# A change to a kernel

A Trainium2 kernel in raw Bass. Each change is traced through the code before it is run; then its result is given, and at the end why.

## The inputs

From the reference program:

~~~python
kernel_name = 'mk_cond_resid_d2_seqx_r8_0d1b16'
~~~

The reference program's inputs, by name, type and shape:

~~~text
x: float32 [8, 128, 512]
itok_Bx16_0_63: int32 [8, 16]
itok_B_207_1644: int32 [8]
itok_B_0_7: int32 [8]
L0_cond_Wq: float32 [4096, 512]
L0_cond_Wk: float32 [1024, 512]
L0_cond_Wv: float32 [1024, 512]
L0_cond_Wo: float32 [512, 4096]
L0_cond_q_norm_w: float32 [128]
L0_cond_k_norm_w: float32 [128]
L0_cond_k_cache: float32 [64, 32, 8, 128]
L0_cond_v_cache: float32 [64, 32, 8, 128]
L1_cond_W: float32 [512, 512]
L1_cond_Wr: float32 [8, 512]
L1_cond_A: float32 [8, 16, 512]
L1_cond_B: float32 [8, 512, 16]
~~~

## The kernel

This version passes the check below. Parts that the changes do not touch are left out, as marked.

~~~python
from contextlib import ExitStack
import numpy as np
import concourse.bass as bass
from concourse import mybir
F32 = mybir.dt.float32
F32R = mybir.dt.float32r
BF16 = mybir.dt.bfloat16
I32 = mybir.dt.int32
U32 = mybir.dt.uint32
ALU = mybir.AluOpType
ACT = mybir.ActivationFunctionType
AX_X = mybir.AxisListType.X
P = 128
B = 8
S = 128
HID = 512
D = 128
HALF = D // 2
HK = 8
REP = 4
PAGES, PSIZE, NPP = 64, 32, 16
L = PSIZE * NPP
KEYS = L + S
KT = KEYS // P
CT = L // P
KH = KEYS // 2
KC = HID // P
QW = REP * D
WW = QW + 2 * D
NH = REP + 1
G = HK * B
E, R = 8, 16
ER = E * R
WL = HID + ER + E
WLH = WL // 2
HB = B // 2
SCALE = 1.0 / float(np.sqrt(D))
NORM_EPS = 1e-6
MASKED = -1e30
LANG_BIAS = 5.0
LORA_SCALING = 32.0 / 16.0
THETA = 10000.0
C_INVF = 0
C_IDENT = C_INVF + HALF
C_EXPERT = C_IDENT + P
C_ROW = C_EXPERT + E
C_SLOT = C_ROW + 1
C_END = C_SLOT + 1
I_BLOCK = 0
I_LEN = I_BLOCK + B * CT
I_LANG = I_LEN + B
I_END = I_LANG + B
TWO_PI = 2.0 * np.pi
TWO_PI_A = 6.28125
TWO_PI_B = float(np.float32(int((TWO_PI - TWO_PI_A) * 2**20) / 2**20))
TWO_PI_C = float(np.float32(TWO_PI - TWO_PI_A - TWO_PI_B))
PI_BELOW = 3.1415925
UNITS = ["O", "T0", "Q", "T1", "Y", "T2", "QT", "KTC", "KV", "KTN", "T3", "TN"]
NU = len(UNITS)
NBANK = 4
TURN_X = {(6, "Q"): 0, (6, "KV"): 1, (7, "Q"): 2, (7, "QT"): 3, (7, "KTC"): 4, (7, "KTN"): 5, (7, "KV"): 6}
def attention_lora(nc, xT, x, wqkv, wo, kv, normw, kpos, consts, ints, w1, wB, out):
    with ExitStack() as ctx:
        def sb(name, shape, dt=F32):
            return ctx.enter_context(nc.sbuf_tensor(name, shape, dt))
        def sem(name):
            return ctx.enter_context(nc.semaphore(name))
# ... lines 68 to 70 left out
        wo_raw = sb("wo_raw", [P, REP * HID])
        wo_hi, wo_lo = sb("wo_hi", [P, REP * HID], F32R), sb("wo_lo", [P, REP * HID], F32R)
# ... lines 73 to 116 left out
        ident = cst[:, C_IDENT:C_IDENT + P]
        wh = w_hi[:].rearrange("p (k n) -> p k n", k=KC)
        wl = w_lo[:].rearrange("p (k n) -> p k n", k=KC)
        wrw = w_raw[:].rearrange("p (k n) -> p k n", k=KC)
        ps_s = ctx.enter_context(nc.psum_tensor("ps_s", [P, 2, 2, 512], F32))
        ps_w = ctx.enter_context(nc.psum_tensor("ps_w", [P, NBANK, 512], F32))
        s_ints, s_cst, s_tables = sem("ints_landed"), sem("consts_landed"), sem("norms_and_key_numbers_landed")
        s_xt = [sem(f"x_transposed{n}_landed") for n in range(3)]
        s_y, s_out = [sem("x_first_half_landed"), sem("x_second_half_landed")], sem("out_stored")
        s_w0 = [sem(f"first_wqkv{k}_landed") for k in range(KC)]
        s_wraw, s_woraw = sem("wqkv_landed"), sem("wo_landed")
        s_kv = [sem("kv0_landed"), sem("kv1_landed")]
        pe_q, pe_kv, pe_qt, pe_ktc, pe_ktn = sem("pe_q"), sem("pe_kv"), sem("pe_qt"), sem("pe_ktc"), sem("pe_ktn")
        pe_s, pe_t, pe_tn, pe_o, pe_y = sem("pe_s"), sem("pe_t"), sem("pe_tn"), sem("pe_o"), sem("pe_y")
        pe_xt, pe_ar, pe_ht, pe_out = sem("pe_xt"), sem("pe_ar"), sem("pe_ht"), sem("pe_out")
        a_xhi, a_whi, a_wohi = sem("a_xhi"), sem("a_whi"), sem("a_wohi")
        a_sincos, a_exp, a_q, a_kv, a_sq = sem("a_sincos"), sem("a_exp"), sem("a_q"), sem("a_kv"), sem("a_sq")
        a_qt, a_ktc, a_ktn, a_pt, a_norm, a_o = sem("a_qt"), sem("a_ktc"), sem("a_ktn"), sem("a_pt"), sem("a_norm"), sem("a_o")
        a_vhi, a_table, a_h, a_ge, a_ht = sem("a_vhi"), sem("a_table"), sem("a_h"), sem("a_ge"), sem("a_ht")
        d_tab, d_xlo, d_wlo, d_wolo, d_rows = sem("d_tab"), sem("d_xlo"), sem("d_wlo"), sem("d_wolo"), sem("d_rows")
        d_mask, d_bias, d_ang, d_ss, d_u, d_m2 = sem("d_mask"), sem("d_bias"), sem("d_ang"), sem("d_ss"), sem("d_u"), sem("d_m2")
        d_qt, d_ktc, d_ktn, d_max, d_pt = sem("d_qt"), sem("d_ktc"), sem("d_ktn"), sem("d_max"), sem("d_pt")
        d_recip, d_olo, d_y = sem("d_recip"), sem("d_olo"), sem("d_y")
        d_base, d_gate, d_lg, d_gd, d_hg, d_ht, d_fin = sem("d_base"), sem("d_gate"), sem("d_lg"), sem("d_gd"), sem("d_hg"), sem("d_ht"), sem("d_fin")
        d_mark, p_mark = sem("d_mark"), sem("p_mark")
        p_init, p_ms, p_rstd, p_wr, p_m1, p_rot = sem("p_init"), sem("p_ms"), sem("p_rstd"), sem("p_wr"), sem("p_m1"), sem("p_rot")
        p_v, p_rows = sem("p_v"), sem("p_rows")
        def has(i, off):
            return not isinstance(i, int) or 0 <= i + off < G
        def wait(eng, s, i, off, per=1, nth=None):
            add = off * per + (per if nth is None else nth)
            if isinstance(i, int):
                if i + off >= 0:
                    eng.wait_ge(s, i * per + add)
            else:
                eng.wait_ge(s, (i if per == 1 else i * per) + add)
        def carry(eng, i, mark):
            if not isinstance(i, int):
                eng.sem_inc(mark, 1)
        def wait_kv(eng, i, off):
            eng.wait_ge(s_kv[off % 2], i * 32 + 64 * (off // 2 + 1))
        def bank(unit):
            return ps_w[:, UNITS.index(unit) % NBANK, :]
        FREES = {"O": (d_olo, 1, 1, -1), "T0": (d_pt, 5, 1, 0), "Q": (a_q, 1, 1, 2), "T1": (d_pt, 5, 2, 0),
                 "QT": (d_qt, 1, 1, 1), "KTC": (d_ktc, 1, 1, 1), "KTN": (d_ktn, 1, 1, 1), "Y": (d_y, 1, 1, -1),
                 "T2": (d_pt, 5, 3, 0), "KV": (a_kv, 1, 1, 2), "T3": (d_pt, 5, 4, 0), "TN": (d_pt, 5, 5, 0)}
        def first_keys(i, b):
            return isinstance(i, int) and i == 0 and b == -1
        def first_steps_x(i, b):
            if not (isinstance(i, int) and i == 0 and -1 <= b <= 3):
                return ()
            return (2, 3) if b < 0 else (b + 4,)
        def turned(i, b, unit):
            return TURN_X.get((b, unit)) if isinstance(i, int) and i == G - B else None
        def wait_bank(pe, i, b, unit):
            n = UNITS.index(unit)
            while True:
                n -= NBANK
                if n < 0:
                    n, b = n + NU, b - 1
                if b < -2:
                    return
                s, per, nth, off = FREES[UNITS[n]]
                if turned(i, b, UNITS[n]) is not None:
                    pe.wait_ge(d_xlo, B + turned(i, b, UNITS[n]) + 1)
                    return
                if has(i, b + off):
                    wait(pe, s, i, b + off, per, nth)
                    return
        def next_split(i, k):
            return (i >> 3) * SPLITS + (SPLITS + k + 1)
        SPLITS = KC + 2
        def three_passes(out_ap, pairs, start=True, stop=True, before=None):
            n = len(pairs)
            last = None
            for k, (a_hi, a_lo, b_hi, b_lo) in enumerate(pairs):
                if before is not None:
                    before(k)
                nc.tensor.matmul(out_ap, a_hi, b_hi, start=start and k == 0, stop=False)
                nc.tensor.matmul(out_ap, a_hi, b_lo, start=False, stop=False)
                last = nc.tensor.matmul(out_ap, a_lo, b_hi, start=False, stop=stop and k == n - 1)
            return last
        def last_step(i, b):
            return isinstance(i, int) and i == G - B and b == B
        def base_banks(b):
            return [(ps_s[:, b % 2, 1, 0:HID - WLH], slice(WLH, HID)), (ps_s[:, b % 2, 0, 0:WLH], slice(0, WLH))]
        def expert_bank(b):
            return ps_s[:, b % 2, 1, HID - WLH:WLH]
        def result_bank(b):
            if b == B - 1:
                return ps_s[:, 1, 0, :]
            return ps_w[:, 2 + b % 2, :] if b % 4 < 2 else ps_s[:, 0, b % 2, :]
        kpos_stage = raw[:, 1, 0:KEYS]
        def xt_stage(half, c0, c1):
            return y[:, half * HB:(half + 1) * HB, :].rearrange("p b h -> p (b h)").rearrange(
                "p (k n) -> p k n", k=KC)[:, :, c0 * S:c1 * S]
        hflat = ps[:].rearrange("p h k -> p (h k)")
        block = ctx.enter_context(nc.Block())
        @block.sync
        def _(sp):
            def x_transposed(n, half, c0, c1):
                sp.dma_start(xt_stage(half, c0, c1), xT[half].rearrange("p (k n) -> p k n", k=KC)[:, :, c0 * S:c1 * S]
                             ).then_inc(s_xt[n], 16)
            sp.dma_start(cin[:], ints[:, :]).then_inc(s_ints, 16)
            sp.dma_start(cst[:], consts[:, :]).then_inc(s_cst, 16)
            x_transposed(0, 0, 0, 2)
            for k in range(KC):
                sp.dma_start(wrw[:, k, :], wqkv[0].rearrange("p (k n) -> p k n", k=KC)[:, k, :]).then_inc(s_w0[k], 16)
            sp.dma_start(kpos_stage, kpos[:, :]).then_inc(s_tables, 16)
            sp.dma_start(nw[:].rearrange("p h d -> p (h d)"), normw[:, :]).then_inc(s_tables, 16)
            x_transposed(1, 0, 2, 4)
            x_transposed(2, 1, 0, 4)
            sp.dma_start(wo_raw[:], wo[0]).then_inc(s_woraw, 16)
            for half in range(2):
                sp.wait_ge(d_xlo, (half + 1) * HB)
                sp.dma_start(y[:, half * HB:(half + 1) * HB, :], x[half * HB:(half + 1) * HB].rearrange("b s h -> s b h")
                             ).then_inc(s_y[half], 16)
            def next_weights(h):
                sp.wait_ge(d_wlo, h * SPLITS)
                sp.dma_start(w_raw[:], wqkv[h]).then_inc(s_wraw, 16)
                sp.wait_ge(d_wolo, h * 4)
                sp.dma_start(wo_raw[:], wo[h]).then_inc(s_woraw, 16)
            for h in range(1, HK):
                next_weights(h)
            sp.wait_ge(d_wlo, HK * SPLITS)
            sp.dma_start(w_raw[:, 0:KC * WL], w1[:, :]).then_inc(s_wraw, 16)
            sp.wait_ge(d_wolo, HK * 4)
            sp.dma_start(wo_raw[:, 0:HID], wB[:, :]).then_inc(s_woraw, 16)
            for b in range(B):
                sp.wait_ge(d_fin, b + 1)
                sp.dma_start(out[b], y[:, b, :]).then_inc(s_out, 16)
            sp.wait_ge(s_out, 16 * B)
        @block.gpsimd
        def _(pool):
            nc.gpsimd.memset(mhalf[:], -0.5).then_inc(p_init, 1)
            nc.gpsimd.memset(top[:], 0.0).then_inc(p_init, 1)
            def gather(b):
                pool.wait_ge(d_rows, 1)
                nc.gpsimd.tensor_scalar(rows[:, b % B, :], rows[:, b % B, :], float(PAGES * PSIZE), None,
                                        ALU.add).then_inc(p_rows, 1)
            def gather_dma(i, b):
                wait(pool, p_rows, i, b)
                wait(pool, pe_ktc, i, b - 2)
                wait(pool, p_v, i, b - 2, 2)
                carry(pool, i, p_mark)
                for t in range(CT):
                    pool.indirect_dma_start(kv_raw[:, b % 2, t, :], None, kv[:, :],
                                            bass.IndirectOffsetOnAxis(rows[:, b % B, t:t + 1], 0)
                                            ).then_inc(s_kv[b % 2], 16)
            def step(i, b):
                g1 = b + 1
                if has(i, g1):
                    wait(pool, d_ss, i, g1)
                    carry(pool, i, p_mark)
                    nc.gpsimd.tensor_scalar(meansq[:], sumsq[:], 1.0 / D, NORM_EPS, ALU.mult, ALU.add).then_inc(p_ms, 1)
                    wait(pool, p_ms, i, g1)
                    nc.gpsimd.tensor_tensor(rstd[:], meansq[:], mhalf[:], ALU.pow).then_inc(p_rstd, 1)
                    wait(pool, p_rstd, i, g1)
                    wait(pool, d_u, i, g1 - 1)
                    nc.gpsimd.tensor_tensor(wr[:], nw[:], rstd[:].unsqueeze(2).to_broadcast([P, NH, D]),
                                            ALU.mult).then_inc(p_wr, 1)
                    wait(pool, d_u, i, g1)
                    wait(pool, pe_ktn, i, g1 - 1)
                    if first_keys(i, b):
                        pool.wait_ge(a_sincos, 2)
                    nc.gpsimd.tensor_tensor(rot[:].rearrange("p h (t d) -> p (h t) d", t=2),
                                            u[:].rearrange("p h (t d) -> p (h t) d", t=2),
                                            cos[:, g1 % B, :].unsqueeze(1).to_broadcast([P, 2 * NH, HALF]),
                                            ALU.mult).then_inc(p_m1, 1)
                    wait(pool, p_m1, i, g1)
                    wait(pool, d_m2, i, g1)
                    for a, c in ((0, HALF), (HALF, 0)):
                        nc.gpsimd.tensor_tensor(rot[:, :, a:a + HALF], rot[:, :, a:a + HALF],
                                                m2[:, :, c:c + HALF], ALU.add).then_inc(p_rot, 1)
                if has(i, b):
                    cached, new = kv_raw[:, b % 2, :, D:2 * D], raw[:, b % 2, QW + D:WW]
                    wait(pool, a_vhi, i, b, 2)
                    nc.gpsimd.tensor_tensor(v_lo[:, 0:CT, :], cached, v_hi[:, 0:CT, :].bitcast(F32), ALU.subtract).then_inc(p_v, 1)
                    nc.gpsimd.tensor_tensor(v_lo[:, CT, :], new, v_hi[:, CT, :].bitcast(F32), ALU.subtract).then_inc(p_v, 1)
                    if has(i, b + 2):
                        gather(b + 2)
                        gather_dma(i, b + 2)
            pool.wait_ge(d_rows, 1)
            for b in range(2):
                gather(b)
            for b in range(2):
                gather_dma(0, b)
            pool.wait_ge(s_tables, 32)
            pool.wait_ge(p_init, 2)
            for b in range(-2, B):
                step(0, b)
            for i in range(B, G - B, B):
# ... lines 309 to 313 left out
        def _(act):
            def split_w(k0, k1, c0, c1):
                nc.scalar.activation(wh[:, k0:k1, c0:c1], wrw[:, k0:k1, c0:c1], ACT.Copy).then_inc(a_whi, 1)
            def split_wo(h):
                c = slice(h * HID, (h + 1) * HID)
                nc.scalar.activation(wo_hi[:, c], wo_raw[:, c], ACT.Copy).then_inc(a_wohi, 1)
            def split_x(b):
                half, c = b // HB, b % HB
                if b == 0 or b == 2 or b == HB:
                    act.wait_ge(s_xt[(b > 0) + (b > 2)], 16)
                nc.scalar.activation(xt_hi[:, :, b * S:(b + 1) * S], xt_stage(half, c, c + 1), ACT.Copy).then_inc(a_xhi, 1)
            def expert_products(b):
                act.wait_ge(pe_ar, b + 1)
                act.wait_ge(d_lg, b + 1)
                if b < B - 1:
                    act.wait_ge(d_base, 2 * b + 1)
                nc.scalar.activation(hflat[:, b * ER:(b + 1) * ER], expert_bank(b)[:, 0:ER], ACT.Copy).then_inc(a_h, 1)
            def sines():
                act.wait_ge(d_ang, 1)
                ang = ps[:, 0, 0:B * HALF].rearrange("p (b d) -> p b d", b=B)
                absang = ps[:, 1, 0:B * HALF].rearrange("p (b d) -> p b d", b=B)
                nc.scalar.activation(sin[:, :, 0:HALF], ang, ACT.Sin).then_inc(a_sincos, 1)
                nc.scalar.activation(cos[:], absang, ACT.Sin, bias=halfpi[:, 0:1], scale=-1.0).then_inc(a_sincos, 1)
                act.wait_ge(a_table, 1)
                nc.scalar.activation(unused[:], mhalf[:, 0:1], ACT.Exp).then_inc(a_table, 1)
            def turn_x(i, b, unit):
                c = turned(i, b, unit)
                if c is not None:
                    act.wait_ge(pe_xt, c + 1)
                    nc.scalar.activation(xt_hi[:, :, c * S:(c + 1) * S], bank(unit).rearrange("p (k s) -> p k s", k=KC),
                                         ACT.Copy).then_inc(a_xhi, 1)
            def step(i, b):
                g1, g2 = b + 1, b + 2
                last_head = isinstance(i, int) and i == G - B
                def exps(h):
                    wait(act, d_max, i, b, 4, h + 1)
                    nc.scalar.activation(ps[:, h, :], ps[:, h, :], ACT.Exp, bias=negmax[:, b % 2, h:h + 1], scale=-1.0,
                                         accum_out=rowsum[:, b % 2, h:h + 1]).then_inc(a_exp, 1)
                def norm(h):
                    wait(act, d_recip, i, b, 4, h + 1)
                    nc.scalar.activation(ps[:, h, :], ps[:, h, :], ACT.Copy, scale=recip[:, b % 2, h:h + 1]).then_inc(a_norm, 1)
                def probs(h):
                    wait(act, pe_t, i, b, 4, h + 1)
                    nc.scalar.activation(pt_hi[:, 0:CT, h, :], bank(f"T{h}").rearrange("p (t q) -> p t q", t=CT),
                                         ACT.Copy).then_inc(a_pt, 1)
                def cached_keys():
                    wait(act, pe_ktc, i, g1)
                    nc.scalar.activation(kt_hi[:, 0:L], bank("KTC"), ACT.Copy).then_inc(a_ktc, 1)
                def query_weights(k):
                    if has(i, B):
                        if k == 0:
                            wait(act, pe_q, i, B - 1)
                            act.wait_ge(s_wraw, i * 2 + 16)
                        split_w(k, k + 1, 0, QW)
                def second_layer_weights(k):
                    if last_head:
                        if k == 0:
                            wait(act, pe_kv, i, B - 1)
                            act.wait_ge(s_wraw, 16 * HK)
                        nc.scalar.activation(w_hi[:, k * WL:(k + 1) * WL], w_raw[:, k * WL:(k + 1) * WL], ACT.Copy).then_inc(a_whi, 1)
                def output_weights(h):
                    if h == 0:
                        wait(act, pe_y, i, -1)
                        act.wait_ge(s_woraw, i * 2 + 16)
                    split_wo(h)
                if has(i, g1):
                    wait(act, pe_kv, i, g1)
                    wait(act, p_v, i, g1 - 2, 2)
                    nc.scalar.activation(raw[:, g1 % 2, QW:WW], bank("KV")[:, 0:2 * D], ACT.Copy).then_inc(a_kv, 1)
                    wait(act, a_kv, i, g1)
                    wait(act, a_q, i, g1)
                    wait(act, d_m2, i, g1 - 1)
                    wait(act, p_m1, i, g1 - 1)
                    nc.scalar.activation(u[:].rearrange("p h d -> p (h d)"), raw[:, g1 % 2, 0:QW + D], ACT.Square).then_inc(a_sq, 1)
                if first_keys(i, b):
                    sines()
# ... lines 390 to 410 left out
                if last_step(i, b):
                    act.wait_ge(pe_s, 4 * G)
                    act.wait_ge(s_woraw, 16 * (HK + 1))
                    nc.scalar.activation(kt_hi[:, 0:HID], wo_raw[:, 0:HID], ACT.Copy).then_inc(a_wohi, 1)
                    expert_products(1)
                    expert_products(2)
                if has(i, b):
# ... lines 418 to 421 left out
                    nc.scalar.activation(v_hi[:, 0:CT, :], kv_raw[:, b % 2, :, D:2 * D], ACT.Copy).then_inc(a_vhi, 1)
                    nc.scalar.activation(v_hi[:, CT, :], raw[:, b % 2, QW + D:WW], ACT.Copy).then_inc(a_vhi, 1)
                    exps(2)
                    norm(2)
                if has(i, g2):
                    wait(act, pe_q, i, g2)
                    wait(act, d_u, i, g2 - 2)
                    if isinstance(i, int) and i == 0 and g2 == 1:
                        act.wait_ge(d_mask, B)
                    nc.scalar.activation(raw[:, g2 % 2, 0:QW], bank("Q"), ACT.Copy).then_inc(a_q, 1)
                turn_x(i, b, "Q")
                if b == 1:
# ... lines 434 to 481 left out
            for k in range(KC):
                act.wait_ge(s_w0[k], 16)
                split_w(k, k + 1, 0, QW)
            split_w(0, KC // 2, QW, WW)
            split_w(KC // 2, KC, QW, WW)
            for b in range(-2, B):
                step(0, b)
# ... lines 489 to 493 left out
            def second_expert(c):
                act.wait_ge(d_gd, c + 1)
                nc.scalar.activation(ge[:, c * HB:(c + 1) * HB], gd[:, c * HB:(c + 1) * HB], ACT.Exp).then_inc(a_ge, 1)
            def gated(c):
                act.wait_ge(pe_ht, c + 1)
                nc.scalar.activation(pt_hi[:, c, :, :].rearrange("p h q -> p (h q)"), ps_w[:, c, :], ACT.Copy).then_inc(a_ht, 1)
# ... lines 500 to 508 left out
                expert_products(b)
            second_expert(1)
            gated(1)
        @block.vector
        def _(dve):
            def low(out_ap, full, hi):
                return nc.vector.tensor_tensor(out_ap, full, hi.bitcast(F32), ALU.subtract)
            def split_w(k0, k1, c0, c1):
                low(wl[:, k0:k1, c0:c1], wrw[:, k0:k1, c0:c1], wh[:, k0:k1, c0:c1]).then_inc(d_wlo, 1)
            def split_wo(i, h):
                dve.wait_ge(a_wohi, (i >> 1) + (h + 1))
                c = slice(h * HID, (h + 1) * HID)
                low(wo_lo[:, c], wo_raw[:, c], wo_hi[:, c]).then_inc(d_wolo, 1)
            def split_x(b):
                half, c = b // HB, b % HB
                dve.wait_ge(a_xhi, b + 1)
                low(xt_lo[:, :, b * S:(b + 1) * S], xt_stage(half, c, c + 1), xt_hi[:, :, b * S:(b + 1) * S]).then_inc(d_xlo, 1)
            def masks(b0, b1):
                for b in range(b0, b1):
                    nc.vector.tensor_scalar(mask[:, b, :], kpos_stage, lenf[:, b:b + 1], MASKED, ALU.is_ge,
                                            ALU.mult).then_inc(d_mask, 1)
            def biases():
                for b in range(B):
                    nc.vector.tensor_scalar(lang_bias[:, b, :], cst[:, C_EXPERT:C_ROW], langf[:, b:b + 1], LANG_BIAS,
                                            ALU.is_equal, ALU.mult).then_inc(d_bias, 1)
            def biased(b):
                dve.wait_ge(pe_ar, b + 1)
                nc.vector.tensor_tensor(logits[:, b, :], expert_bank(b)[:, ER:ER + E], lang_bias[:, b, :],
                                        ALU.add).then_inc(d_lg, 1)
            def add_base(b):
                for product, cols in base_banks(b):
                    nc.vector.tensor_tensor(y[:, b, cols], product, y[:, b, cols], ALU.add).then_inc(d_base, 1)
            def turn_x(i, b, unit):
                c = turned(i, b, unit)
                if c is not None:
                    dve.wait_ge(a_xhi, B + c + 1)
                    low(xt_lo[:, :, c * S:(c + 1) * S], bank(unit).rearrange("p (k s) -> p k s", k=KC),
                        xt_hi[:, :, c * S:(c + 1) * S]).then_inc(d_xlo, 1)
            def step(i, b):
                g1 = b + 1
                last_head = isinstance(i, int) and i == G - B
                def halves(keys):
                    return keys.rearrange("p (c k) -> p c k", c=2)
                def rowmax(h):
                    wait(dve, pe_s, i, b, 4, h + 1)
                    wait(dve, pe_tn, i, b - 1)
                    carry(dve, i, d_mark)
                    nc.vector.tensor_tensor_reduce(out=halves(ps[:, h, :]), in0=ps_s[:, h % 2, :, 0:KH], in1=halves(mask[:, b % B, :]),
                                                   scale=-SCALE, scalar=3.0e38, op0=ALU.add, op1=ALU.min,
                                                   accum_out=negmax[:, b % 2, h:h + 1]).then_inc(d_max, 1)
                def over_sum(h):
                    wait(dve, a_exp, i, b, 4, h + 1)
                    wait(dve, a_norm, i, b - 2, 4)
                    nc.vector.reciprocal(recip[:, b % 2, h:h + 1], rowsum[:, b % 2, h:h + 1]).then_inc(d_recip, 1)
                def probs(h):
                    wait(dve, a_pt, i, b, 5, h + 1)
                    low(pt_lo[:, 0:CT, h, :], bank(f"T{h}").rearrange("p (t q) -> p t q", t=CT),
                        pt_hi[:, 0:CT, h, :]).then_inc(d_pt, 1)
                def cached_keys():
                    wait(dve, a_ktc, i, g1)
                    low(kt_lo[:, 0:L], bank("KTC"), kt_hi[:, 0:L]).then_inc(d_ktc, 1)
                def query_weights(k):
                    if has(i, B):
                        dve.wait_ge(a_whi, next_split(i, k))
                        split_w(k, k + 1, 0, QW)
                def key_value_weights(c):
                    if has(i, B):
                        dve.wait_ge(a_whi, next_split(i, KC + c))
                        split_w(c * KC // 2, (c + 1) * KC // 2, QW, WW)
                def second_layer_weights(k):
                    if last_head:
                        dve.wait_ge(a_whi, SPLITS * HK + k + 1)
                        c = slice(k * WL, (k + 1) * WL)
                        low(w_lo[:, c], w_raw[:, c], w_hi[:, c]).then_inc(d_wlo, 1)
                if isinstance(i, int) and i == 0 and b == 0:
                    dve.wait_ge(d_mask, B)
                if has(i, b):
                    rowmax(0)
# ... lines 587 to 591 left out
                    nc.vector.tensor_reduce(sumsq[:], u[:], AX_X, ALU.add).then_inc(d_ss, 1)
                if first_keys(i, b):
                    dve.wait_ge(s_tables, 32)
                    masks(0, B - 2)
                    dve.wait_ge(a_sincos, 2)
                    nc.vector.tensor_scalar(sin[:, :, HALF:D], sin[:, :, 0:HALF], -1.0, None, ALU.mult).then_inc(d_tab, 1)
                    dve.wait_ge(d_tab, 1)
                if b == B - 1:
                    second_layer_weights(2)
                if b == 1:
                    split_wo(i, 2)
                if b == B - 2:
                    query_weights(3)
                    second_layer_weights(0)
                if has(i, b):
                    over_sum(1)
                if b == B - 2:
                    key_value_weights(0)
                if last_step(i, b):
                    dve.wait_ge(d_bias, B)
                    biased(0)
                    add_base(0)
                if has(i, b - 1):
                    wait(dve, a_o, i, b - 1)
                    low(o_lo[:], bank("O"), o_hi[:]).then_inc(d_olo, 1)
                if last_step(i, b):
                    dve.wait_ge(a_wohi, 4 * HK + 1)
                    low(kt_lo[:, 0:HID], wo_raw[:, 0:HID], kt_hi[:, 0:HID]).then_inc(d_wolo, 1)
                    for c in (1, 2):
                        biased(c)
# ... lines 622 to 624 left out
                if has(i, g1):
                    wait(dve, p_wr, i, g1)
                    wait(dve, d_ss, i, g1)
                    nc.vector.tensor_tensor(u[:].rearrange("p h d -> p (h d)"), raw[:, g1 % 2, 0:QW + D],
                                            wr[:].rearrange("p h d -> p (h d)"), ALU.mult).then_inc(d_u, 1)
                if has(i, b):
# ... lines 631 to 633 left out
                    wait(dve, p_rot, i, g1 - 1, 2)
                    nc.vector.tensor_tensor(m2[:], u[:], sin[:, g1 % B, :].unsqueeze(1).to_broadcast([P, NH, D]),
                                            ALU.mult).then_inc(d_m2, 1)
                if first_keys(i, b):
                    masks(B - 2, B)
                    biases()
                if has(i, b):
                    rowmax(3)
                    probs(0)
                if b == 1:
                    split_wo(i, 3)
                if b == B - 3:
                    query_weights(0)
                if b == B - 2:
                    key_value_weights(1)
                turn_x(i, b, "Q")
                if b == B - 1:
                    second_layer_weights(3)
                if b >= 0:
                    for c in first_steps_x(i, b):
                        split_x(c)
                if has(i, b):
                    probs(1)
                    over_sum(3)
# ... lines 658 to 665 left out
                if first_keys(i, b):
                    cached_keys()
                if has(i, g1):
                    wait(dve, a_qt, i, g1)
                    low(qt_lo[:], bank("QT"), qt_hi[:]).then_inc(d_qt, 1)
                    if not first_keys(i, b):
                        cached_keys()
                    wait(dve, a_ktn, i, g1)
                    low(kt_lo[:, L:KEYS], bank("KTN")[:, 0:S], kt_hi[:, L:KEYS]).then_inc(d_ktn, 1)
                if b == 0:
                    split_wo(i, 0)
                if b == B - 3:
                    query_weights(1)
                for unit in ("QT", "KTC", "KV", "KTN"):
                    turn_x(i, b, unit)
                if has(i, b):
                    probs(3)
                    wait(dve, a_pt, i, b, 5)
                    low(pt_lo[:, CT, :, :].rearrange("p h q -> p (h q)"), bank("TN"),
                        pt_hi[:, CT, :, :].rearrange("p h q -> p (h q)")).then_inc(d_pt, 1)
                if b == 0:
                    split_wo(i, 1)
                if b == B - 3:
                    query_weights(2)
                if first_keys(i, b):
                    for c in first_steps_x(i, b):
                        split_x(c)
                if b == B - 2:
                    second_layer_weights(1)
            n_tab = [0]
            def tab(ins):
                ins.then_inc(d_gate, 1)
                n_tab[0] += 1
                dve.wait_ge(d_gate, n_tab[0])
# ... lines 700 to 714 left out
            tab(nc.vector.tensor_copy(turns, whole))
            def query_weights(k):
                dve.wait_ge(a_whi, k + 1)
                split_w(k, k + 1, 0, QW)
            split_x(0)
            split_x(1)
            for k in range(KC):
                query_weights(k)
            for c in range(2):
                dve.wait_ge(a_whi, KC + c + 1)
                split_w(c * KC // 2, (c + 1) * KC // 2, QW, WW)
            for part in (TWO_PI_A, TWO_PI_B, TWO_PI_C):
                tab(nc.vector.scalar_tensor_tensor(out=ang, in0=turns, scalar=-part, in1=ang, op0=ALU.mult, op1=ALU.add))
# ... lines 728 to 737 left out
            def largest(b):
                dve.wait_ge(d_lg, b + 1)
                nc.vector.max(out=top[:, b, 0:8], in_=logits[:, b, :]).then_inc(d_gate, 1)
                n_tab[0] += 1
            def gates(c):
                half = slice(c * HB, (c + 1) * HB)
                batches = range(c * HB, (c + 1) * HB)
                def first_index(n, values):
                    for b in batches:
                        nc.vector.max_index(out=topi[:, n, b, :], in_max=top[:, b, n:n + 8], in_values=values[:, b, :]).then_inc(d_gate, 1)
                    n_tab[0] += HB
                    dve.wait_ge(d_gate, n_tab[0])
                    tab(nc.vector.tensor_copy(topf[:, n, half].unsqueeze(2), topi[:, n, half, 0:1]))
                    tab(nc.vector.tensor_tensor(gate[:, n, half, :], cst[:, C_EXPERT:C_ROW].unsqueeze(1).to_broadcast([P, HB, E]),
                                                topf[:, n, half].unsqueeze(2).to_broadcast([P, HB, E]), ALU.is_equal))
                dve.wait_ge(d_gate, n_tab[0])
                nc.vector.tensor_tensor(gd[:, half].unsqueeze(2), top[:, half, 1:2], top[:, half, 0:1], ALU.subtract).then_inc(d_gd, 1)
                first_index(0, logits)
                tab(nc.vector.scalar_tensor_tensor(out=others[:, half, :], in0=gate[:, 0, half, :], scalar=MASKED, in1=logits[:, half, :],
# ... lines 757 to 771 left out
            def gated(c):
                dve.wait_ge(a_ht, c + 1)
                low(pt_lo[:, c, :, :].rearrange("p h q -> p (h q)"), ps_w[:, c, :],
                    pt_hi[:, c, :, :].rearrange("p h q -> p (h q)")).then_inc(d_ht, 1)
            def add_experts(b):
                dve.wait_ge(pe_out, b + 1)
                nc.vector.tensor_tensor(y[:, b, :], result_bank(b), y[:, b, :], ALU.add).then_inc(d_fin, 1)
# ... lines 779 to 802 left out
        def _(pe):
            def turn_x(i, b, unit):
                c = turned(i, b, unit)
                if c is None:
                    return
                wait(pe, d_y, i, c)
                wait_bank(pe, i, b, unit)
                for k in range(KC):
                    last = nc.tensor.transpose(bank(unit)[:, k * S:(k + 1) * S], y[:, c, k * P:(k + 1) * P], ident)
                last.then_inc(pe_xt, 1)
            w1h = w_hi[:, 0:KC * WL].rearrange("p (k n) -> p k n", k=KC)
            w1l = w_lo[:, 0:KC * WL].rearrange("p (k n) -> p k n", k=KC)
            def x_tiles(b, c0, c1):
                return [(xt_hi[:, k, b * S:(b + 1) * S], xt_lo[:, k, b * S:(b + 1) * S], w1h[:, k, c0:c1], w1l[:, k, c0:c1])
                        for k in range(KC)]
            def free_second_layer(b):
                pe.wait_ge(d_xlo, B + b + 1)
                if b < 2:
                    pe.wait_ge(d_max, 4 * G - 1 + b)
                else:
                    pe.wait_ge(a_h, b - 1)
                    pe.wait_ge(d_base, 2 * (b - 1))
            def second_layer(b):
                if b == 0:
                    pe.wait_ge(d_wlo, SPLITS * HK + KC)
                free_second_layer(b)
                for k, (a_hi, a_lo, b_hi, b_lo) in enumerate(x_tiles(b, 0, WL)):
                    for n, (a, w) in enumerate(((a_hi, b_hi), (a_hi, b_lo), (a_lo, b_hi))):
                        for half in range(2):
                            last = nc.tensor.matmul(ps_s[:, b % 2, half, 0:WLH], a, w[:, half * WLH:(half + 1) * WLH],
                                                    start=k == 0 and n == 0, stop=k == KC - 1 and n == 2)
                last.then_inc(pe_ar, 1)
            def step(i, b):
                g1, g2 = b + 1, b + 2
                tok = slice(g2 % B * S, (g2 % B + 1) * S)
                def scores(h):
                    if h == 0:
# ... lines 840 to 842 left out
                    if h >= 2:
                        wait(pe, d_max, i, b, 4, h - 1)
                    else:
                        wait(pe, d_max, i, b - 1, 4, h + 3)
                    qh, ql = qt_hi[:, h * S:(h + 1) * S], qt_lo[:, h * S:(h + 1) * S]
# ... lines 848 to 852 left out
                def turn_cached_keys():
                    wait_kv(pe, i, g1)
                    wait_bank(pe, i, b, "KTC")
                    for t in range(CT):
                        last = nc.tensor.transpose(bank("KTC")[:, t * P:(t + 1) * P], kv_raw[:, g1 % 2, t, 0:D], ident)
                    last.then_inc(pe_ktc, 1)
                def project_keys_values():
                    if b == -2:
                        pe.wait_ge(d_wlo, SPLITS)
                    if g2 == B:
                        pe.wait_ge(d_wlo, next_split(i, SPLITS - 1))
                    wait_bank(pe, i, b, "KV")
                    three_passes(bank("KV")[:, 0:2 * D], [(xt_hi[:, k, tok], xt_lo[:, k, tok], wh[:, k, QW:WW], wl[:, k, QW:WW])
                                                          for k in range(KC)]).then_inc(pe_kv, 1)
                def turn_probs(h):
                    wait(pe, a_norm, i, b, 4, h + 1)
                    wait_bank(pe, i, b, f"T{h}")
                    for t in range(CT):
                        last = nc.tensor.transpose(bank(f"T{h}")[:, t * S:(t + 1) * S], ps[:, h, t * P:(t + 1) * P], ident)
                    last.then_inc(pe_t, 1)
# ... lines 873 to 890 left out
                    turn_probs(0)
                if has(i, g2):
                    if isinstance(i, int) and i == 0:
                        pe.wait_ge(d_xlo, min(g2, B - 1) + 1)
                    wait_bank(pe, i, b, "Q")
                    def weights_split(k):
                        if b == -2:
                            pe.wait_ge(d_wlo, k + 1)
                        if g2 == B:
                            pe.wait_ge(d_wlo, next_split(i, k))
                    three_passes(bank("Q"), [(xt_hi[:, k, tok], xt_lo[:, k, tok], wh[:, k, 0:QW], wl[:, k, 0:QW])
                                             for k in range(KC)], before=weights_split).then_inc(pe_q, 1)
                turn_x(i, b, "Q")
                if has(i, b):
                    scores(3)
                    turn_probs(1)
                if has(i, b - 1):
                    wait(pe, d_olo, i, b - 1)
                    wait_bank(pe, i, b, "Y")
                    def output_weights_split(h):
                        if (b - 1) % B == 0:
                            pe.wait_ge(d_wolo, (i >> 1) + (h + 1))
                    three_passes(bank("Y"), [(o_hi[:, h * S:(h + 1) * S], o_lo[:, h * S:(h + 1) * S],
                                              wo_hi[:, h * HID:(h + 1) * HID], wo_lo[:, h * HID:(h + 1) * HID])
                                             for h in range(REP)], before=output_weights_split).then_inc(pe_y, 1)
                if has(i, b):
                    turn_probs(2)
                if first_keys(i, b):
                    project_keys_values()
                    turn_cached_keys()
                if has(i, g1):
# ... lines 922 to 959 left out
            def turn_gated(c):
                pe.wait_ge(d_hg, c + 1)
                for j in range(HB):
                    b = c * HB + j
                    last = nc.tensor.transpose(ps_w[:, c, j * S:(j + 1) * S], hflat[:, b * ER:(b + 1) * ER], ident)
                last.then_inc(pe_ht, 1)
            def lora(b):
                c, j = b // HB, b % HB
                if j == 0:
                    pe.wait_ge(d_ht, c + 1)
                if b == 0:
                    pe.wait_ge(d_wolo, 4 * HK + 1)
                if b == 2:
                    pe.wait_ge(d_base, 2 * (B - 1))
                    pe.wait_ge(a_h, B - 1)
                if 4 <= b < B - 1:
                    pe.wait_ge(d_fin, b - 3)
                three_passes(result_bank(b), [(pt_hi[:, c, j, :], pt_lo[:, c, j, :], kt_hi[:, 0:HID], kt_lo[:, 0:HID])],
                             start=b < B - 1).then_inc(pe_out, 1)
            turn_gated(0)
            second_layer(B - 2)
            free_second_layer(B - 1)
            three_passes(expert_bank(B - 1), x_tiles(B - 1, HID, WL)).then_inc(pe_ar, 1)
            for b in range(HB):
                lora(b)
            last_base = x_tiles(B - 1, 0, HID)
            three_passes(result_bank(B - 1), last_base[0:KC // 2], stop=False)
            turn_gated(1)
# ... lines 988 to 990 left out
def kernel(**inputs):
# ... lines 992 to 995 left out
    def tiles(m):
        return m.reshape(KC, P, -1).transpose(1, 0, 2).reshape(P, -1)
    x = a["x"]
    xT = x.transpose(2, 0, 1).reshape(KC, P, 2, B * S // 2).transpose(2, 1, 0, 3).reshape(2, P, -1)
    q, k, v = (a["L0_cond_" + n].T for n in ("Wq", "Wk", "Wv"))
    wqkv = np.stack([tiles(np.concatenate([q[:, h * QW:(h + 1) * QW], k[:, h * D:(h + 1) * D], v[:, h * D:(h + 1) * D]], 1))
                     for h in range(HK)])
    wo = a["L0_cond_Wo"].T.reshape(HK, REP, D, HID).transpose(0, 2, 1, 3).reshape(HK, P, -1)
    kv = np.concatenate([a["L0_cond_k_cache"], a["L0_cond_v_cache"]], -1).transpose(2, 0, 1, 3).reshape(HK * PAGES * PSIZE, 2 * D)
    normw = np.broadcast_to(np.concatenate([a["L0_cond_q_norm_w"]] * REP + [a["L0_cond_k_norm_w"]]), (P, NH * D))
    w1 = tiles(np.concatenate([a["L1_cond_W"].T, a["L1_cond_A"].reshape(ER, HID).T, a["L1_cond_Wr"].T], 1))
    wB = a["L1_cond_B"].transpose(0, 2, 1).reshape(ER, HID)
    consts = np.zeros((P, C_END), np.float32)
    consts[:, C_INVF:C_IDENT] = np.float32(1) / (THETA ** (np.arange(0, D, 2) / D)).astype(np.float32)
# ... lines 1010 to 1025 left out
    args = {n: nc.dram_tensor(n, m.shape, mybir.dt.from_np(m.dtype), kind="ExternalInput").ap() for n, m in arrays.items()}
    out = nc.dram_tensor("out", (B, S, HID), F32, kind="ExternalOutput").ap()
# ... lines 1028 to 1031 left out
~~~

## The check

Each version is built for the chip and then run in the instruction-level simulator with its race detector on. The run must end, and the outputs must be finite and agree with the reference within bounds. A version can fail by a data race, a semaphore race, a deadlock, NaN or inf, wrong values, a read of memory that it has not written, or a refusal by the build. The simulator fills memory that was never written with NaN and refuses most reads of bytes that still belong to an earlier tile.

## Change 1, to the kernel above

~~~diff
--- before.py
+++ after.py
@@ -141,6 +141,7 @@
         d_mark, p_mark = sem("d_mark"), sem("p_mark")
         p_init, p_ms, p_rstd, p_wr, p_m1, p_rot = sem("p_init"), sem("p_ms"), sem("p_rstd"), sem("p_wr"), sem("p_m1"), sem("p_rot")
         p_v, p_rows = sem("p_v"), sem("p_rows")
+        p_wlo, p_wolo = sem("p_wlo"), sem("p_wolo")
         def has(i, off):
             return not isinstance(i, int) or 0 <= i + off < G
         def wait(eng, s, i, off, per=1, nth=None):
@@ -232,15 +233,18 @@
                 sp.dma_start(y[:, half * HB:(half + 1) * HB, :], x[half * HB:(half + 1) * HB].rearrange("b s h -> s b h")
                              ).then_inc(s_y[half], 16)
             def next_weights(h):
-                sp.wait_ge(d_wlo, h * SPLITS)
+                if h == 1:
+                    sp.wait_ge(d_wlo, SPLITS)
+                else:
+                    sp.wait_ge(p_wlo, (h - 1) * SPLITS)
                 sp.dma_start(w_raw[:], wqkv[h]).then_inc(s_wraw, 16)
-                sp.wait_ge(d_wolo, h * 4)
+                sp.wait_ge(p_wolo, h * 4)
                 sp.dma_start(wo_raw[:], wo[h]).then_inc(s_woraw, 16)
             for h in range(1, HK):
                 next_weights(h)
-            sp.wait_ge(d_wlo, HK * SPLITS)
+            sp.wait_ge(p_wlo, (HK - 1) * SPLITS)
             sp.dma_start(w_raw[:, 0:KC * WL], w1[:, :]).then_inc(s_wraw, 16)
-            sp.wait_ge(d_wolo, HK * 4)
+            sp.wait_ge(p_wolo, HK * 4)
             sp.dma_start(wo_raw[:, 0:HID], wB[:, :]).then_inc(s_woraw, 16)
             for b in range(B):
                 sp.wait_ge(d_fin, b + 1)
@@ -263,8 +267,28 @@
                     pool.indirect_dma_start(kv_raw[:, b % 2, t, :], None, kv[:, :],
                                             bass.IndirectOffsetOnAxis(rows[:, b % B, t:t + 1], 0)
                                             ).then_inc(s_kv[b % 2], 16)
+            def low(out_ap, full, hi):
+                return nc.gpsimd.tensor_tensor(out_ap, full, hi.bitcast(F32), ALU.subtract)
+            def split_wo(i, h):
+                pool.wait_ge(a_wohi, (i >> 1) + (h + 1))
+                c = slice(h * HID, (h + 1) * HID)
+                low(wo_lo[:, c], wo_raw[:, c], wo_hi[:, c]).then_inc(p_wolo, 1)
+            def query_weights(i, k):
+                if has(i, B):
+                    pool.wait_ge(a_whi, next_split(i, k))
+                    low(wl[:, k, 0:QW], wrw[:, k, 0:QW], wh[:, k, 0:QW]).then_inc(p_wlo, 1)
+            def key_value_weights(i, c):
+                if has(i, B):
+                    pool.wait_ge(a_whi, next_split(i, KC + c))
+                    k = slice(c * KC // 2, (c + 1) * KC // 2)
+                    low(wl[:, k, QW:WW], wrw[:, k, QW:WW], wh[:, k, QW:WW]).then_inc(p_wlo, 1)
             def step(i, b):
                 g1 = b + 1
+                if b == 1:
+                    split_wo(i, 2)
+                if b == B - 2:
+                    query_weights(i, 3)
+                    key_value_weights(i, 0)
                 if has(i, g1):
                     wait(pool, d_ss, i, g1)
                     carry(pool, i, p_mark)
@@ -288,6 +312,10 @@
                     for a, c in ((0, HALF), (HALF, 0)):
                         nc.gpsimd.tensor_tensor(rot[:, :, a:a + HALF], rot[:, :, a:a + HALF],
                                                 m2[:, :, c:c + HALF], ALU.add).then_inc(p_rot, 1)
+                if b == 1:
+                    split_wo(i, 3)
+                if b == B - 2:
+                    key_value_weights(i, 1)
                 if has(i, b):
                     cached, new = kv_raw[:, b % 2, :, D:2 * D], raw[:, b % 2, QW + D:WW]
                     wait(pool, a_vhi, i, b, 2)
@@ -296,6 +324,12 @@
                     if has(i, b + 2):
                         gather(b + 2)
                         gather_dma(i, b + 2)
+                if b == 0:
+                    split_wo(i, 0)
+                    split_wo(i, 1)
+                if b == B - 3:
+                    for k in range(3):
+                        query_weights(i, k)
             pool.wait_ge(d_rows, 1)
             for b in range(2):
                 gather(b)
@@ -515,10 +549,6 @@
                 return nc.vector.tensor_tensor(out_ap, full, hi.bitcast(F32), ALU.subtract)
             def split_w(k0, k1, c0, c1):
                 low(wl[:, k0:k1, c0:c1], wrw[:, k0:k1, c0:c1], wh[:, k0:k1, c0:c1]).then_inc(d_wlo, 1)
-            def split_wo(i, h):
-                dve.wait_ge(a_wohi, (i >> 1) + (h + 1))
-                c = slice(h * HID, (h + 1) * HID)
-                low(wo_lo[:, c], wo_raw[:, c], wo_hi[:, c]).then_inc(d_wolo, 1)
             def split_x(b):
                 half, c = b // HB, b % HB
                 dve.wait_ge(a_xhi, b + 1)
@@ -567,14 +597,6 @@
                 def cached_keys():
                     wait(dve, a_ktc, i, g1)
                     low(kt_lo[:, 0:L], bank("KTC"), kt_hi[:, 0:L]).then_inc(d_ktc, 1)
-                def query_weights(k):
-                    if has(i, B):
-                        dve.wait_ge(a_whi, next_split(i, k))
-                        split_w(k, k + 1, 0, QW)
-                def key_value_weights(c):
-                    if has(i, B):
-                        dve.wait_ge(a_whi, next_split(i, KC + c))
-                        split_w(c * KC // 2, (c + 1) * KC // 2, QW, WW)
                 def second_layer_weights(k):
                     if last_head:
                         dve.wait_ge(a_whi, SPLITS * HK + k + 1)
@@ -598,15 +620,10 @@
                     dve.wait_ge(d_tab, 1)
                 if b == B - 1:
                     second_layer_weights(2)
-                if b == 1:
-                    split_wo(i, 2)
                 if b == B - 2:
-                    query_weights(3)
                     second_layer_weights(0)
                 if has(i, b):
                     over_sum(1)
-                if b == B - 2:
-                    key_value_weights(0)
                 if last_step(i, b):
                     dve.wait_ge(d_bias, B)
                     biased(0)
@@ -640,12 +657,6 @@
                 if has(i, b):
                     rowmax(3)
                     probs(0)
-                if b == 1:
-                    split_wo(i, 3)
-                if b == B - 3:
-                    query_weights(0)
-                if b == B - 2:
-                    key_value_weights(1)
                 turn_x(i, b, "Q")
                 if b == B - 1:
                     second_layer_weights(3)
@@ -672,10 +683,6 @@
                         cached_keys()
                     wait(dve, a_ktn, i, g1)
                     low(kt_lo[:, L:KEYS], bank("KTN")[:, 0:S], kt_hi[:, L:KEYS]).then_inc(d_ktn, 1)
-                if b == 0:
-                    split_wo(i, 0)
-                if b == B - 3:
-                    query_weights(1)
                 for unit in ("QT", "KTC", "KV", "KTN"):
                     turn_x(i, b, unit)
                 if has(i, b):
@@ -683,10 +690,6 @@
                     wait(dve, a_pt, i, b, 5)
                     low(pt_lo[:, CT, :, :].rearrange("p h q -> p (h q)"), bank("TN"),
                         pt_hi[:, CT, :, :].rearrange("p h q -> p (h q)")).then_inc(d_pt, 1)
-                if b == 0:
-                    split_wo(i, 1)
-                if b == B - 3:
-                    query_weights(2)
                 if first_keys(i, b):
                     for c in first_steps_x(i, b):
                         split_x(c)
@@ -824,7 +827,7 @@
                     pe.wait_ge(d_base, 2 * (b - 1))
             def second_layer(b):
                 if b == 0:
-                    pe.wait_ge(d_wlo, SPLITS * HK + KC)
+                    pe.wait_ge(d_wlo, SPLITS + KC)
                 free_second_layer(b)
                 for k, (a_hi, a_lo, b_hi, b_lo) in enumerate(x_tiles(b, 0, WL)):
                     for n, (a, w) in enumerate(((a_hi, b_hi), (a_hi, b_lo), (a_lo, b_hi))):
@@ -860,7 +863,7 @@
                     if b == -2:
                         pe.wait_ge(d_wlo, SPLITS)
                     if g2 == B:
-                        pe.wait_ge(d_wlo, next_split(i, SPLITS - 1))
+                        pe.wait_ge(p_wlo, next_split(i, SPLITS - 1) - SPLITS)
                     wait_bank(pe, i, b, "KV")
                     three_passes(bank("KV")[:, 0:2 * D], [(xt_hi[:, k, tok], xt_lo[:, k, tok], wh[:, k, QW:WW], wl[:, k, QW:WW])
                                                           for k in range(KC)]).then_inc(pe_kv, 1)
@@ -897,7 +900,7 @@
                         if b == -2:
                             pe.wait_ge(d_wlo, k + 1)
                         if g2 == B:
-                            pe.wait_ge(d_wlo, next_split(i, k))
+                            pe.wait_ge(p_wlo, next_split(i, k) - SPLITS)
                     three_passes(bank("Q"), [(xt_hi[:, k, tok], xt_lo[:, k, tok], wh[:, k, 0:QW], wl[:, k, 0:QW])
                                              for k in range(KC)], before=weights_split).then_inc(pe_q, 1)
                 turn_x(i, b, "Q")
@@ -909,7 +912,7 @@
                     wait_bank(pe, i, b, "Y")
                     def output_weights_split(h):
                         if (b - 1) % B == 0:
-                            pe.wait_ge(d_wolo, (i >> 1) + (h + 1))
+                            pe.wait_ge(p_wolo, (i >> 1) + (h + 1))
                     three_passes(bank("Y"), [(o_hi[:, h * S:(h + 1) * S], o_lo[:, h * S:(h + 1) * S],
                                               wo_hi[:, h * HID:(h + 1) * HID], wo_lo[:, h * HID:(h + 1) * HID])
                                              for h in range(REP)], before=output_weights_split).then_inc(pe_y, 1)
@@ -968,7 +971,7 @@
                 if j == 0:
                     pe.wait_ge(d_ht, c + 1)
                 if b == 0:
-                    pe.wait_ge(d_wolo, 4 * HK + 1)
+                    pe.wait_ge(d_wolo, 1)
                 if b == 2:
                     pe.wait_ge(d_base, 2 * (B - 1))
                     pe.wait_ge(a_h, B - 1)
~~~

### Trace

1. Hunks in order.
   - New semaphores `p_wlo`, `p_wolo`.
   - SP: the gates on `w_raw` and `wo_raw` reloads move to `p_wlo`/`p_wolo`, except that of `w_raw` at h == 1.
   - Pool: new `low`, `split_wo`, `query_weights`, `key_value_weights`, writing `wo_lo` and `wl`, reading `wo_raw`, `wrw`, `wo_hi`, `wh`.
   - Pool `step`: calls at b = 0, 1, B-3, B-2.
   - DVE: the same helpers and calls removed; the initial splits stay.
   - PE: `second_layer` waits `d_wlo` for `SPLITS + KC`; KV and Q wait `p_wlo`; Y waits `p_wolo`; `lora` waits `d_wolo` for 1.

2. Counts of `wlo`. `SPLITS` = KC + 2 = 6. DVE's prologue gives `d_wlo` 6. Pool increments 4 + 2 per head where `has(i, B)`, so for i = 0..48: 7 × 6 = 42. For i = 0, Q at g2 == 8 waits `next_split(0,k) - 6` = k + 1, and KV waits 6. For i = 24, the base is 3 × 6 = 18, so 19..22 and 24. For i = 48, the KV wait is 42. Pool's order at each head is query 0,1,2 (end of step 5), query 3, kv 0 (start of step 6), kv 1. So value k+1 means split k is done. SP: h = 2 waits 6, h = 7 waits 36, the `w1` load waits 42. All are reachable and exact.

3. Remaining `d_wlo`: 6, plus 4 from `second_layer_weights`, is 10 = `SPLITS + KC`. The prologue waits on PE (`k + 1`, `SPLITS` at b == -2) are still met by DVE's splits. No printed wait asks for more.

4. Counts of `wolo`. Pool gives 4 per head, 32 in all, in the order 0,1 (step 0), 2,3 (step 1). Y at b = 1 waits `(i >> 1) + h + 1`: 1..4 for i = 0, 13..16 for i = 24, 29..32 for i = 56. SP waits h*4 and 32. `d_wolo` is now incremented only by the `kt_lo` split in `last_step`, once, and `lora(0)` waits 1. Closed.

5. Is `w_raw` overwritten under a reader? For h = 1 SP waits `d_wlo` 6, whose DVE splits waited on `a_whi`, so both readers are done. For h = 2 the contents are wqkv[1], read by ACT and then Pool; `p_wlo` 6 follows Pool's wait on `a_whi` 12. The `w1` load after 42 covers wqkv[7]. `wo_raw` follows the same way with `p_wolo`. Pool's increments sit on the subtractions themselves, and the Trainium skill's GPSIMD page says a writing instruction completes only when all eight cores' writes have landed.

6. Does Pool read landed DMA data? Pool waits for `a_wohi` or `a_whi`; ACT waited `s_woraw` (`i*2+16`) or `s_wraw` before its first split of the head. i = 8 asks for 32 on `s_woraw`, the second load. The chain is transitive through ACT's completions.

7. Does Pool overwrite `wl` while PE reads it? ACT's `query_weights(0)` waits `pe_q` at index i + B - 1, the last Q of this head, and every `a_whi` Pool waits on follows it. For the K/V columns, ACT's own K/V split code is partly left out; DVE formerly had only the same `a_whi` wait before the same write. The printed `second_layer_weights` waits `pe_kv`. Pool's wait value `next_split(i, KC + c)` is unchanged, and it inherits whatever order ACT supplied. For `wo_lo`, ACT's `output_weights(0)` waits `pe_y` at i - 1.

8. Does ACT overwrite `wh` or `wo_hi` before Pool has read it? Pool read → `p_wlo` → PE's Q or KV at g2 == B → later `pe_q` → ACT's wait in the next head. For `wo_hi`: `p_wolo` → Y → `pe_y` → ACT. Both edges were moved with the semaphores.

9. DVE and Pool now both write `w_lo`. DVE prologue write → `d_wlo` → PE → `pe_q` → ACT → `a_whi` → Pool. At the end, Pool's head-7 write → `p_wlo` 42 → PE → `pe_kv` index 63 → ACT → `a_whi` 49 → DVE's `low(w_lo[:, c], ...)`. The 648-column slices straddle the old 768-column blocks, but PE's in-order stream finished Q before that KV, so every block is covered.

10. Operand legality: the operands are in SBUF, two tensor inputs and one F32R output, the same form as Pool's existing `v_lo` subtraction with a `bitcast(F32)`. Pool touches no PSUM here. No on-chip tensor grows. Pool reads nothing on its own engine that these instructions wrote, so the warning about Pool cores running past each other has no reader here.

11. Deadlock, Pool step 1: `split_wo(i, 2)` waits on ACT before Pool issues `p_ms`, `p_rstd`, `p_wr` for g1 = 2. Could ACT's split 2 need those? Their only outside consumer printed is DVE's `u` multiplication through `p_wr`. DVE formerly waited for the same `a_wohi` value before `over_sum(1)`, ahead of `u` in its own stream; so ACT's split could not depend on `d_u` for g1 and still have run. ACT's printed waits on Pool in step 1 are `p_v` at g1 - 2 = 0 and `p_m1` at g1 - 1 = 1, both issued in Pool step 0.

12. `split_wo(i, 3)` follows the rotation of g1 = 2, which needs `d_u`, `d_m2` and `pe_ktn` at index 1. PE step 1 reaches Y after Q, `scores(3)` and `turn_probs(1)`; DVE's `u` and `m2` come before `rowmax(3)` and use nothing of Y(0). `o_lo` for index 0 needs O(0) and ACT's `o_hi` copy (`a_o`), not Y(0). ACT copies `bank("Q")` before its b == 1 block, and PE issues Q before Y. No cycle. `p_v` for b = 1 is delayed behind this split, but its printed consumers (ACT at g1 - 2, `gather_dma` at b - 2) are in the next step or later.

13. Step 6: query 3 and kv 0 come before `p_ms` for g1 = 7. DVE used to wait both before `u`, so the argument of step 11 holds. kv 1 comes after the rotation and before `v_lo`; DVE formerly waited it before `probs(1)`. PE's Q at g2 == 8 needs `p_wlo` +4, already before the rotation; KV needs +6, needing `d_m2` for g1 = 7, which precedes `rowmax(3)` on DVE. Nothing on the way to that `d_m2` waits for Q(8).

14. Ends of steps 0 and 5: Pool waits for splits 0,1 and query 0,1,2 after issuing its gathers. DVE made its last such wait at its step end, before any of its next step; Pool's next `p_wr` goes to DVE's next step, and its next `p_rot` needs `d_u` and `d_m2` from there. SP alternates the same two loads in the same order, so it brings no new circular wait. The middle-loop remainder and some ACT lines are left out and give no printed conflict.

15. Semaphore races: `p_wlo` and `p_wolo` are raised by Pool alone, `d_wlo` and `d_wolo` by DVE alone, each without a clear. The waits DVE lost, on `a_whi` and `a_wohi`, guarded only the moved splits, their reads and their writes; its later splits wait afresh for `SPLITS * HK + k + 1` and `4 * HK + 1`.

16. Weighing: counts, buffer reuse and wait order all close. The riskiest new access is Pool's overwrite of `wl`, closed by `pool.wait_ge(a_whi, next_split(i, k))` behind ACT's `wait(act, pe_q, i, B - 1)`. The main residual risk is a cycle through unprinted ACT lines. The forecast is that the version passes.

Verdict before the run: it passes the check (chance of passing: 85 in 100).

### Result

The version passed the check. It also gave the right result on a Trainium2 chip.

## Why change 1 passed

A near version deadlocked:

~~~text
DeadlockException: Deadlock detected!
simulate(): machine quiescent with 15 timeline(s) still parked — deadlock:
  Core 0: DVE waits for PL, PL waits for ACT, ACT waits for DVE.
  Core 0: DVE is stuck at I-6052 (EventSemaphore, just before kernel.py:643): p_wr (Sem181) is 2 and must be >= 3. PL I-215 (TensorTensor, kernel.py:302) would add 1, but comes 4 instructions after I-208, where PL is stuck; 61 more instructions would add to it.
  Core 0: PL is stuck at I-208 (TensorTensor, kernel.py:271): a_wohi (Sem133) is 3 and must be >= 4. ACT I-2568 (Activation, kernel.py:351) would add 1, but comes 3 instructions after I-2564, where ACT is stuck; 29 more instructions would add to it.
[cut]
~~~

From that version to this one:

~~~diff
--- before.py
+++ after.py
@@ -287,9 +287,7 @@
                 if b == 1:
                     split_wo(i, 2)
-                    split_wo(i, 3)
                 if b == B - 2:
                     query_weights(i, 3)
                     key_value_weights(i, 0)
-                    key_value_weights(i, 1)
                 if has(i, g1):
                     wait(pool, d_ss, i, g1)
@@ -315,4 +313,8 @@
                         nc.gpsimd.tensor_tensor(rot[:, :, a:a + HALF], rot[:, :, a:a + HALF],
                                                 m2[:, :, c:c + HALF], ALU.add).then_inc(p_rot, 1)
+                if b == 1:
+                    split_wo(i, 3)
+                if b == B - 2:
+                    key_value_weights(i, 1)
                 if has(i, b):
                     cached, new = kv_raw[:, b % 2, :, D:2 * D], raw[:, b % 2, QW + D:WW]
~~~

The change could most easily have broken at Pool's wait for ACT's fourth `wo` split in step b = 1. `split_wo(i, 3)` waits for `a_wohi` 4. ACT does that split late in the step, behind work that needs DVE, and DVE needs Pool's `p_wr` for its `u` multiplication.

Here Pool issues the `p_ms`, `p_rstd`, `p_wr` and `p_rot` instructions first and calls `split_wo(i, 3)` after them. DVE gets `p_wr` 3 and runs on, and ACT reaches the split.

The near version had `split_wo(i, 3)` directly after `split_wo(i, 2)`, ahead of `p_ms`. Its message closes the ring:
- Pool is stuck at I-208 with `a_wohi` 3 of 4.
- DVE is stuck on `p_wr` 2 of 3, whose increment, I-215, lies behind I-208.
- ACT is stuck at I-2564, before its split I-2568, waiting for DVE.

Which DVE product ACT awaited is not printed; likely one issued after `u`, such as the `d_recip` of `over_sum(2)`, for which ACT's `norm(2)` waits. In the former kernel DVE made this wait only after `rowmax(3)` and `probs(0)`. The call `key_value_weights(i, 1)` was moved the same way; whether it alone would hang is not run.

The deciding rule comes from the message and the program order in the code: a wait placed ahead of an increment that its own producer needs never ends.

The trace in hindsight. The forecast was right. Steps 11 and 12 decided it: third split before `p_wr`, fourth after the rotation.

Step 12 is false in "`gather_dma` at b - 2) are in the next step or later": `gather_dma(i, b + 2)` runs in the same Pool step and waits for `p_v` of index b, so b = 1 there. It is harmless, since both `p_v` increments precede it on Pool.

Steps 7, 12 and 14 rest partly on left-out ACT and DVE lines. Step 11 infers from the former DVE order. The passing run settles the doubt about a cycle through unprinted ACT lines in the simulator, and the chip run gave the right result.

To carry over. When work that waits on a second engine moves to another queue, check at each new position which increments of that queue come behind the wait, and whether the second engine needs them, directly or through a third, before it can satisfy it.
